# A change to a kernel

A Trainium2 kernel in Tile. Each change is traced through the code before it is run; then its result is given, and at the end why.

## The kernel

This version passes the check below.

~~~python
from contextlib import ExitStack, nullcontext
import concourse.bass as bass
import concourse.tile as tile
from concourse import mybir
from concourse.masks import make_identity
from concourse._compat import with_exitstack
F32 = mybir.dt.float32
BF16 = mybir.dt.bfloat16
AF = mybir.ActivationFunctionType
ALU = mybir.AluOpType
AX = mybir.AxisListType
P = 128
LN_EPS = 1e-5
Z_EPS = 1e-6
BLK = 16
@with_exitstack
def linear_attention_gated_by_fp4_ffn(
    ctx: ExitStack,
    tc: tile.TileContext,
    src: bass.AP,
    Wq: bass.AP,
    bq: bass.AP,
    Wk: bass.AP,
    bk: bass.AP,
    Wv: bass.AP,
    bv: bass.AP,
    Wo: bass.AP,
    bo: bass.AP,
    W1: bass.AP,
    b1: bass.AP,
    W2: bass.AP,
    b2: bass.AP,
    g1: bass.AP,
    be1: bass.AP,
    g2: bass.AP,
    be2: bass.AP,
    w_gate: bass.AP,
    w_up: bass.AP,
    w_down: bass.AP,
    out: bass.AP,
):
    nc = tc.nc
    B, S, D = src.shape
    HD = Wq.shape[1]
    DH = 64
    FF = W1.shape[1]
    I = w_gate.shape[0]
    ND = D // P
    NH = HD // P
    NF = FF // P
    NI = -(-I // P)
    TAIL = I - (NI - 1) * P
    IH = I // 2
    TB = 2
    T = TB * P
    NB = S // T
    NBLK = B * NB
    HALF = 512
    NSUB = 2 * NB
    const = ctx.enter_context(tc.tile_pool(name="const", bufs=1))
    batch = ctx.enter_context(tc.tile_pool(name="batch", bufs=2))
    work = ctx.enter_context(tc.tile_pool(name="work", bufs=2))
    small = ctx.enter_context(tc.tile_pool(name="small", bufs=4))
    dram = ctx.enter_context(tc.tile_pool(name="dram", bufs=2 * NB, space=bass.MemoryType.DRAM))
    ps = ctx.enter_context(tc.tile_pool(name="ps", bufs=4, space=bass.MemoryType.PSUM))
    pacc = ctx.enter_context(tc.tile_pool(name="pacc", bufs=2, space=bass.MemoryType.PSUM))
    def mm_tile(name):
        return ps.tile([P, 512], F32, tag="mm", name=name)
    def acc_tile(name, tag="acc"):
        return pacc.tile([P, 512], F32, tag=tag, name=name)
    def rows_of(dst, n):
        b, bi = divmod(n, NB)
        return dst[b, bi * T : (bi + 1) * T, :].rearrange("(p j) d -> p j d", j=TB)
    def mm(*args, **kw):
        return tc.keep_in_program_order(nc.tensor.matmul(*args, **kw))
    def tr(*args, **kw):
        return tc.keep_in_program_order(nc.tensor.transpose(*args, **kw))
    in_order = [True]
    class Ordered:
        def __init__(self, engine):
            self.engine = engine
        def __getattr__(self, name):
            op = getattr(self.engine, name)
            def call(*args, **kw):
                ins = op(*args, **kw)
                return tc.keep_in_program_order(ins) if in_order[0] else ins
            return call
    vector, scalar = Ordered(nc.vector), Ordered(nc.scalar)
    x_k = {}
    def load_x(n):
        x_k[n] = work.tile([P, TB, D], F32, tag="x_k", name=f"x_k_{n}")
        nc.sync.dma_start(x_k[n], rows_of(src, n))
    def load_when(dep, t, v, eng=nc.sync):
        if dep is not None:
            first = t[:1, 0, :1] if len(t.shape) == 3 else t[:1, :1]
            nc.gpsimd.tensor_copy(first, dep[:1, :1])
        eng.dma_start(t, v)
    def as_rows(v):
        return v.rearrange("(o f) -> o f", o=1).to_broadcast([P, v.shape[0]])
    load_x(0)
    wk_sb = const.tile([P, ND, HD], F32, name="wk_sb")
    wk_r = Wk.rearrange("(c p) f -> p c f", p=P)
    bk1 = const.tile([P, HD], F32, name="bk1")
    def load_wk(f, eng):
        fs = slice(f * HALF, (f + 1) * HALF)
        eng.dma_start(wk_sb[:, :, fs], wk_r[:, :, fs])
        eng.dma_start(bk1[:, fs], as_rows(bk[fs]))
    load_wk(0, nc.scalar)
    load_x(1)
    load_wk(1, nc.scalar)
    ident = const.tile([P, P], F32, name="ident")
    make_identity(nc, ident)
    warm = mm_tile("warm")
    for _ in range(24):
        tr(warm[:, :P], ident, ident)
    neg_half = const.tile([P, TB], F32, name="neg_half")
    nc.gpsimd.memset(neg_half, -0.5)
    neg_one = const.tile([P, 1], F32, name="neg_one")
    nc.gpsimd.memset(neg_one, -1.0)
    ones = const.tile([P, P], F32, name="ones")
    nc.gpsimd.memset(ones, 1.0)
    wq_sb = const.tile([P, ND, HD], F32, name="wq_sb")
    w1_sb = const.tile([P, ND, FF], F32, name="w1_sb")
    w2_sb = const.tile([P, NF, D], F32, name="w2_sb")
    row_tiles = {
        name: const.tile([P, 1, D], F32, name=f"{name}_r")
        for name in ("bo", "g1", "shift", "g2", "be2")
    }
    rows = {name: t.to_broadcast([P, TB, D]) for name, t in row_tiles.items()}
    def by_chunks(w):
        return w.rearrange("(c p) f -> p c f", p=P)
    def load_row(name, v, dep):
        load_when(dep, row_tiles[name][:, 0, :], as_rows(v))
    later = {
        0: [lambda dep: load_row("bo", bo, dep)],
        2: [lambda dep: load_when(dep, wq_sb, by_chunks(Wq))],
        3: [lambda dep: load_when(dep, w1_sb, by_chunks(W1))],
        4: [
            lambda dep: load_row("g1", g1, dep),
            lambda dep: load_row("shift", be1, dep),
            lambda dep: load_row("g2", g2, dep),
            lambda dep: load_row("be2", be2, dep),
        ],
        5: [lambda dep: load_when(dep, w2_sb, by_chunks(W2))],
    }
    cols = {}
    def add_b2(dep):
        b2_r = work.tile([P, D], F32, tag="s", name="b2_r", bufs=1)
        load_when(dep, b2_r, as_rows(b2))
        shift = row_tiles["shift"][:, 0, :]
        nc.gpsimd.tensor_tensor(shift, shift, b2_r, ALU.add)
    def small_constants():
        vs = (("bq", bq), ("b1", b1), ("bv", bv), ("g1", g1), ("be1", be1))
        n = sum(v.shape[0] // P for _, v in vs)
        brow = work.tile([n, P], F32, tag="z", name="brow", bufs=1)
        r = 0
        for name, v in vs:
            k = v.shape[0] // P
            nc.sync.dma_start(brow[r : r + k, :], v.rearrange("(c p) -> c p", p=P))
            cols[name] = (r, r + k)
            r += k
        yield
        pb = mm_tile("pb")
        tr(pb[:, :n], brow, ident[:n, :n])
        bcol = const.tile([P, n], F32, name="bcol")
        vector.tensor_copy(bcol, pb[:, :n])
        for name, (lo, hi) in cols.items():
            cols[name] = bcol[:, lo:hi]
        vector.tensor_scalar(cols["bq"], cols["bq"], 1.0, None, ALU.add)
        yield
    low = 1.5 * 2.0**22
    def fp4_scale(x, am, name):
        nb = x.shape[1]
        rs = small.tile([P, I // BLK], F32, tag="rs", name=f"rs_{name}")[:, :nb]
        vector.tensor_reduce(am, x, AX.X, ALU.max, apply_absolute_value=True)
        vector.tensor_scalar(am, am, -1.0 / 6.0, -1e-12, ALU.mult, ALU.min)
        vector.reciprocal(rs, am)
        return rs
    def fp4_grid(x, rs, y, out, name, issue=None):
        fp4_rounded(fp4_scaled(x, rs, y, name, issue), y, out)
    def fp4_scaled(x, rs, y, name, issue=None):
        nb = x.shape[1]
        m = work.tile([P, I // BLK, BLK], BF16, tag="ym", name=f"m_{name}")[:, :nb, :]
        vector.scalar_tensor_tensor(
            y, x, 1.0 - 2.0**-24, rs.unsqueeze(2).to_broadcast([P, nb, BLK]), ALU.mult, ALU.mult
        )
        with tc.issue_after(issue) if issue is not None else nullcontext():
            scalar.activation(m, y, AF.Abs, scale=2.0**22)
        return m
    def fp4_rounded(m, y, out):
        vector.scalar_tensor_tensor(y, m, low, y, ALU.max, ALU.add)
        for dst, lo, hi in out:
            vector.scalar_tensor_tensor(
                dst, m[:, lo:hi, :], low, y[:, lo:hi, :], ALU.max, ALU.subtract
            )
    def blocks(x):
        return x.rearrange("p (k e) -> p k e", e=BLK)
    wgu = const.tile([P, ND, 2 * I], F32, name="wgu")
    wd = const.tile([P, NI, D], F32, name="wd")
    nc.gpsimd.memset(wd[TAIL:, NI - 1, :], 0.0)
    NCH = NI + ND
    XBLK = NI * P // BLK
    grid = const.tile([P, NCH * TB, P], BF16, name="grid")
    scale = const.tile([P, NCH * P // BLK, TB], F32, name="scale")
    nc.gpsimd.memset(scale, 0.0)
    qT = const.tile([P, NCH, T], F32, name="qT")
    grid_h = grid[:, : NI * TB, :].rearrange("p (j c) f -> p j (c f)", j=TB)
    nc.gpsimd.memset(grid_h[:, :, I:], 0.0)
    grid_x = grid[:, NI * TB :, :].rearrange("p (c j) f -> p c j f", j=TB)
    def quantize_weight(w, n, name):
        am = small.tile([P, I // BLK], F32, tag="am", name=f"am_{name}")[:, : n // BLK]
        w3 = blocks(w[:, :n])
        rs = fp4_scale(w3, am, name)
        m = fp4_scaled(w3, rs, w3, name)
        yield
        fp4_rounded(m, w3, [(w3, 0, n // BLK)])
        vector.tensor_tensor(
            w3, w3, am.unsqueeze(2).to_broadcast([P, n // BLK, BLK]), ALU.mult
        )
        yield
    def quantize_gu(ks):
        w = work.tile([P, I], F32, tag="h", name=f"wgu_{ks[0]}")
        for i, k in enumerate(ks):
            lo, hi = k * P, (k + 1) * P
            cs = slice(i * D, (i + 1) * D)
            if hi <= I:
                nc.sync.dma_start(w[:, cs], w_gate[lo:hi, :])
            elif lo >= I:
                nc.sync.dma_start(w[:, cs], w_up[lo - I : hi - I, :])
            else:
                nc.sync.dma_start(w[: I - lo, cs], w_gate[lo:I, :])
                nc.sync.dma_start(w[I - lo :, cs], w_up[: hi - I, :])
        yield from quantize_weight(w, len(ks) * D, f"wgu_{ks[0]}")
        for i, k in enumerate(ks):
            pt = mm_tile(f"pwgu_{k}")
            for c in range(ND):
                lo = i * D + c * P
                tr(pt[:, c * P : (c + 1) * P], w[:, lo : lo + P], ident)
            scalar.copy(
                wgu[:, :, k * P : (k + 1) * P], pt[:, : ND * P].rearrange("p (c k) -> p c k", c=ND)
            )
        yield
    def load_down():
        w = work.tile([P, ND, I], F32, tag="big", name="w_down")
        nc.sync.dma_start(w, w_down.rearrange("(k p) i -> p k i", p=P))
        return w
    def quantize_down(w, k):
        yield from quantize_weight(w[:, k, :], I, f"wd_{k}")
        for i0 in range(0, NI, 4):
            n = min(4, NI - i0)
            pt = mm_tile(f"pwd_{k}_{i0}")
            for i in range(n):
                cols = slice((i0 + i) * P, min((i0 + i + 1) * P, I))
                wide = cols.stop - cols.start
                tr(pt[:wide, i * P : (i + 1) * P], w[:, k, cols], ident)
            for lo, hi, rows_ in ((0, n, P),) if i0 + n < NI else ((0, n - 1, P), (n - 1, n, TAIL)):
                scalar.copy(
                    wd[:rows_, i0 + lo : i0 + hi, k * P : (k + 1) * P],
                    pt[:rows_, lo * P : hi * P].rearrange("p (i t) -> p i t", t=P),
                )
        yield
    def stats(x, name, js=range(TB)):
        j0, j1 = js[0], js[-1] + 1
        mv = small.tile([P, TB, 2], F32, tag="mv", name=f"mv_{name}")
        rstd = small.tile([P, TB], F32, tag="rstd", name=f"rstd_{name}")
        for j in js:
            st = small.tile([P, 6], F32, tag="st", name=f"st_{name}_{j}")
            vector.bn_stats(st, x[:, j, :])
            vector.bn_aggr(mv[:, j, :], st)
        vector.tensor_scalar(rstd[:, j0:j1], mv[:, j0:j1, 1], LN_EPS, None, ALU.add)
        nc.gpsimd.tensor_tensor(rstd[:, j0:j1], rstd[:, j0:j1], neg_half[:, j0:j1], ALU.pow)
        return mv, rstd
    def normalize(dst, x, mv, rstd):
        for j in range(TB):
            vector.tensor_scalar(
                dst[:, j, :], x[:, j, :], mv[:, j, 0:1], rstd[:, j : j + 1],
                ALU.subtract, ALU.mult,
            )
    def transposes(x, name):
        pt = mm_tile(f"pt_{name}").rearrange("p (c t) -> p c t", c=ND)
        for c in range(ND):
            for j in range(TB):
                tr(
                    pt[:, c, j * P : (j + 1) * P], x[:, j, c * P : (c + 1) * P], ident
                )
        return pt
    xn_d, xnT_d = {}, {}
    keys = {}
    def keys_stats(n):
        if n not in x_k:
            load_x(n)
        return stats(x_k[n], f"0_{n}")
    def keys_norm(n, mv, rstd):
        xn = work.tile([P, TB, D], F32, tag="xn_k", name=f"xn_k_0_{n}", bufs=3)
        normalize(xn, x_k.pop(n), mv, rstd)
        xn_d[n] = dram.tile([P, TB, D], F32, tag="xn_d", name=f"xn_d_{n}")
        nc.sync.dma_start(xn_d[n], xn)
        return xn
    def keys_xnT(n, xn):
        xnT = work.tile([P, ND, T], F32, tag="xnT_k", name=f"xnT_k_0_{n}", bufs=3)
        scalar.copy(xnT, transposes(xn, f"k_{n}"))
        xnT_d[n] = dram.tile([P, ND, T], F32, tag="xnT_d", name=f"xnT_d_{n}")
        nc.sync.dma_start(xnT_d[n], xnT)
        return xnT
    def keys_in(b, sub):
        f, bi = divmod(sub, NB)
        n = b * NB + bi
        if f == 0:
            keys[b, sub] = [keys_norm(n, *keys_stats(n))]
        else:
            xn = work.tile([P, TB, D], F32, tag="xn_k", name=f"xn_k_1_{n}", bufs=3)
            xnT = work.tile([P, ND, T], F32, tag="xnT_k", name=f"xnT_k_1_{n}", bufs=3)
            keys[b, sub] = [xn, xnT]
            nc.sync.dma_start(xn, xn_d[n])
            nc.sync.dma_start(xnT, xnT_d[n])
    def keys_T(b, sub):
        f, bi = divmod(sub, NB)
        if f == 0:
            keys[b, sub].append(keys_xnT(b * NB + bi, keys[b, sub][0]))
    def key_sums(b, f, tag):
        keys[b, "acc", f] = batch.tile([P, HALF], F32, tag="kacc", name=f"kacc_{b}_{f}")
        keys[b, "pxk", f] = [acc_tile(f"pxk_{b}_{f}_{d}", tag) for d in range(ND)]
    def key_product(xnT, f, j, nm):
        fs = slice(f * HALF, (f + 1) * HALF)
        pk = mm_tile(f"pk_{nm}_{j}")
        for c in range(ND):
            mm(
                pk, xnT[:, c, j * P : (j + 1) * P], wk_sb[:, c, fs],
                start=c == 0, stop=c == ND - 1,
            )
        k1 = work.tile([P, HALF], F32, tag="q1", name=f"k1_{nm}_{j}", bufs=3)
        vector.tensor_tensor(k1, pk, bk1[:, fs], ALU.add)
        e = work.tile([P, HALF], F32, tag="e", name=f"ek_{nm}_{j}", bufs=3)
        scalar.activation(e, k1, AF.Exp, bias=neg_one)
        return k1, e
    def key_elu(b, f, k1, e, nm, first):
        kacc = keys[b, "acc", f]
        kk = work.tile([P, HALF], F32, tag="kk", name=f"kk_{nm}", bufs=3)
        ins = vector.scalar_tensor_tensor(kk, e, 1.0, k1, ALU.min, ALU.max)
        if first:
            nc.gpsimd.tensor_copy(kacc, kk)
        else:
            nc.gpsimd.tensor_tensor(kacc, kacc, kk, ALU.add)
        return kk, ins.ins
    def key_xk(b, f, xn, j, kk, first, last):
        for d in range(ND):
            mm(keys[b, "pxk", f][d], xn[:, j, d * P : (d + 1) * P], kk, start=first, stop=last)
    def keys_k(b, sub):
        f, bi = divmod(sub, NB)
        xn, xnT = keys[b, sub]
        if bi == 0:
            key_sums(b, f, "pxk")
        kks = []
        for j in range(TB):
            nm = f"{b}_{sub}"
            kk, ins = key_elu(
                b, f, *key_product(xnT, f, j, nm), f"{nm}_{j}", bi == 0 and j == 0
            )
            kks.append(kk)
        keys[b, sub].append(kks)
        return ins
    def keys_xk(b, sub):
        f, bi = divmod(sub, NB)
        xn, _, kks = keys.pop((b, sub))
        for j in range(TB):
            key_xk(b, f, xn, j, kks[j], bi == 0 and j == 0, bi == NB - 1 and j == TB - 1)
    kh, m_sb = {}, {}
    def m_of_half(b, f, dep=None, ahead=False):
        nm = f"{b}_{f}"
        fs = slice(f * HALF, (f + 1) * HALF)
        wv = batch.tile([P, ND, HALF], F32, tag="wv", name=f"wv_{nm}", bufs=1)
        load_when(dep, wv, by_chunks(Wv)[:, :, fs])
        wo = batch.tile([P, 4, D], F32, tag="wo", name=f"wo_{nm}", bufs=1)
        load_when(dep, wo, by_chunks(Wo)[:, 4 * f : 4 * f + 4, :])
        if ahead:
            yield
        if f == 0:
            kh[b] = batch.tile([P, NH, 32], F32, tag="kh", name=f"kh_{b}")
            nc.gpsimd.memset(kh[b], 0.0)
        m = m_sb[b, f] = batch.tile([P, 4, D], F32, tag="m", name=f"m_{nm}", bufs=3)
        kacc = keys.pop((b, "acc", f))
        pxk = keys.pop((b, "pxk", f))
        xk = batch.tile([P, ND, HALF], F32, tag="xk", name=f"xk_{nm}", bufs=1)
        for d in range(ND):
            scalar.copy(xk[:, d, :], pxk[d])
        pks = mm_tile(f"pks_{nm}")
        mm(pks[:1, :], ones[:, 0:1], kacc, start=True, stop=True)
        krow = small.tile([1, HALF], F32, tag="krow", name=f"krow_{nm}", bufs=1)
        scalar.copy(krow, pks[:1, :])
        k_d = dram.tile([1, HALF], F32, tag="k_d", name=f"k_d_{nm}", bufs=2)
        nc.sync.dma_start(k_d, krow)
        yield
        ksum = work.tile([P, 4, P], F32, tag="ksum", name=f"ksum_{nm}", bufs=1)
        nc.sync.dma_start(
            ksum, k_d.rearrange("o (c f) -> o c f", c=4).to_broadcast([P, 4, P])
        )
        own = work.tile([P, 4, P], F32, tag="kv", name=f"own_{nm}", bufs=1)
        kcol = small.tile([P, 4], F32, tag="kcol", name=f"kcol_{nm}")
        vector.tensor_tensor(own, ksum, ident.unsqueeze(1).to_broadcast([P, 4, P]), ALU.mult)
        vector.tensor_reduce(kcol, own, AX.X, ALU.add)
        for i in range(2):
            hs = slice(i * DH, (i + 1) * DH)
            r0 = 2 * f + i
            vector.tensor_copy(kh[b][hs, 4 * f : 4 * f + 4, r0], kcol[hs, :])
        yield
        pkv = mm_tile(f"pkv_{nm}")[:, : 4 * DH].rearrange("p (c f) -> p c f", c=4)
        kv = work.tile([P, 4, P], F32, tag="kv", name=f"kv_{nm}", bufs=1)
        nc.gpsimd.memset(kv, 0.0)
        for ci in range(4):
            for d in range(ND):
                for h in range(2):
                    cs = slice(ci * P + h * DH, ci * P + (h + 1) * DH)
                    mm(
                        pkv[h * DH : (h + 1) * DH, ci, :], wv[:, d, cs], xk[:, d, cs],
                        start=d == 0, stop=d == ND - 1,
                    )
        for ci in range(4):
            for h in range(2):
                hs = slice(h * DH, (h + 1) * DH)
                c = 4 * f + ci
                vector.scalar_tensor_tensor(
                    kv[hs, ci, hs], ksum[hs, ci, hs], cols["bv"][hs, c : c + 1],
                    pkv[hs, ci, :], ALU.mult, ALU.add,
                )
        yield
        for c2 in range(2):
            pm = mm_tile(f"pm_{nm}_{c2}").rearrange("p (c d) -> p c d", c=2)
            for ci in range(2):
                mm(
                    pm[:, ci, :], kv[:, 2 * c2 + ci, :], wo[:, 2 * c2 + ci, :],
                    start=True, stop=True,
                )
            scalar.copy(m[:, 2 * c2 : 2 * c2 + 2, :], pm)
        yield
    blk = {n: {} for n in range(NBLK)}
    def load_xn(n):
        blk[n]["xn"] = work.tile([P, TB, D], F32, tag="xn", name=f"xn_{n}", bufs=2)
        nc.sync.dma_start(blk[n]["xn"], xn_d[n])
    def load_xnT(n):
        blk[n]["xnT"] = work.tile([P, ND, T], F32, tag="xnT", name=f"xnT_{n}", bufs=1)
        nc.sync.dma_start(blk[n]["xnT"], xnT_d[n])
    def scales_x(n):
        x3 = blocks(blk[n]["xn"].rearrange("p j d -> p (j d)"))
        blk[n]["rs_x"] = fp4_scale(x3, scale[:, XBLK:, :].rearrange("p k j -> p j k"), f"x_{n}")
    def grid_of_x(n, issue=None):
        xn = blk[n]["xn"]
        y = work.tile([P, TB * D // BLK, BLK], F32, tag="y", name=f"y_{n}", bufs=1)
        per_j = D // BLK
        out = [
            (
                grid_x[:, :, j, :].rearrange("p c (k e) -> p c k e", e=BLK),
                j * per_j, (j + 1) * per_j,
            )
            for j in range(TB)
        ]
        fp4_grid(
            blocks(xn.rearrange("p j d -> p (j d)")), blk[n].pop("rs_x"), y, out, f"x_{n}", issue
        )
        nc.gpsimd.tensor_tensor(xn, xn, rows["bo"], ALU.add)
    def scales_h(n, j):
        blk[n]["rs_h", j] = fp4_scale(blocks(blk[n]["h"][j]), scale[:, : I // BLK, j], f"h_{n}_{j}")
    def grid_of_h(n, j, issue=None):
        h3 = blocks(blk[n]["h"][j])
        fp4_grid(
            h3, blk[n].pop(("rs_h", j)), h3, [(blocks(grid_h[:, j, :I]), 0, I // BLK)],
            f"h_{n}_{j}", issue,
        )
    gridT = {}
    def chunks_of(h, x):
        return slice(0 if h else NI, NCH if x else NI)
    def spread_scales(n, h, x):
        cs = chunks_of(h, x)
        wide = cs.stop - cs.start
        ptT = mm_tile(f"pscale_{n}")[:, :P]
        tr(ptT, scale.rearrange("p k j -> p (k j)"), ident)
        sT = work.tile([P, P], F32, tag="scaleT", name=f"scaleT_{n}", bufs=1)
        scalar.copy(sT, ptT)
        s_d = dram.tile([P, P], F32, tag="scale_d", name=f"scale_d_{n}", bufs=2)
        nc.sync.dma_start(s_d, sT)
        by_block = s_d.rearrange("(c k j) t -> k c (j t)", c=NCH, j=TB)
        for k in range(P // BLK):
            nc.sync.dma_start(
                qT[k * BLK : (k + 1) * BLK, cs, :],
                by_block[k : k + 1, cs, :].to_broadcast([BLK, wide, T]),
            )
    def grid_T(n, lo, hi):
        if n not in gridT:
            gridT[n] = work.tile([P, NCH * TB, P], BF16, tag="gridT", name=f"gridT_{n}", bufs=1)
        nc.sync.dma_start(
            gridT[n][:, lo:hi, :], grid[:, lo:hi, :].rearrange("p m f -> p (m f)"), transpose=True
        )
    def quantized_x(n):
        qx = qT[:, NI:, :]
        t = gridT[n][:, NI * TB :, :].rearrange("p (c j) t -> p c (j t)", j=TB)
        return vector.tensor_tensor(qx, qx, t, ALU.mult)
    def quantized_h(n, j):
        qh = qT[:, :NI, j * P : (j + 1) * P]
        return vector.tensor_tensor(qh, qh, gridT[n][:, j * NI : (j + 1) * NI, :], ALU.mult)
    def gate_up(n):
        blk[n]["h"] = []
        for j in range(TB):
            h = work.tile([P, I], F32, tag="h", name=f"h_{n}_{j}")
            blk[n]["h"].append(h)
            for i in range(2):
                halves = []
                for part in range(2):
                    pg = mm_tile(f"pg_{n}_{j}_{i}_{part}")[:, :IH]
                    lo = part * I + i * IH
                    for c in range(ND):
                        mm(
                            pg, qT[:, NI + c, j * P : (j + 1) * P], wgu[:, c, lo : lo + IH],
                            start=c == 0, stop=c == ND - 1,
                        )
                    halves.append(pg)
                    if part == 0:
                        yield
                hh = h[:, i * IH : (i + 1) * IH]
                scalar.activation(hh, halves[0], AF.Silu)
                ins = vector.tensor_tensor(hh, hh, halves[1], ALU.mult)
                if (j, i) == (1, 0):
                    blk[n]["late"] = ins.ins
                yield
    def down(n, j):
        if j == 0:
            blk[n]["pd"] = acc_tile(f"pd_{n}").rearrange("p (j d) -> p j d", j=TB)
        pd = blk[n]["pd"]
        for i in range(NI):
            mm(
                pd[:, j, :], qT[:, i, j * P : (j + 1) * P], wd[:, i, :], start=i == 0, stop=i == NI - 1
            )
        if j < TB - 1:
            return
        g = work.tile([P, TB, D], F32, tag="g", name=f"g_{n}")
        scalar.activation(g, pd, AF.Silu)
        o = work.tile([P, TB, D], F32, tag="o", name=f"o_{n}")
        x = work.tile([P, TB, D], F32, tag="x", name=f"x_{n}", bufs=1)
        nc.sync.dma_start(x, rows_of(src, n))
        nc.gpsimd.tensor_tensor(o, g, rows["be2"], ALU.mult)
        nc.gpsimd.tensor_tensor(o, o, x, ALU.add)
        nc.gpsimd.tensor_tensor(g, g, rows["g2"], ALU.mult)
        blk[n]["g"], blk[n]["o"] = g, o
    def q_of(n, first=None):
        xnT = blk[n].pop("xnT")
        zq = work.tile([P, NH, T], F32, tag="big", name=f"zq_{n}")
        blk[n]["zq"] = zq
        behind = None
        for cc in range(0, NH, 2):
            pq = mm_tile(f"pq_{n}_{cc}").rearrange("p (c t) -> p c t", c=2)
            q1 = work.tile([P, 2, T], F32, tag="q1", name=f"q1_{n}_{cc}", bufs=3)
            e = work.tile([P, 2, T], F32, tag="e", name=f"e_{n}_{cc}", bufs=3)
            for ci in range(2):
                c = cc + ci
                for d in range(ND):
                    mm(
                        pq[:, ci, :], wq_sb[:, d, c * P : (c + 1) * P], xnT[:, d, :],
                        start=d == 0, stop=d == ND - 1,
                    )
            for ci in range(2):
                c = cc + ci
                scalar.activation(
                    q1[:, ci, :], pq[:, ci, :], AF.Identity, bias=cols["bq"][:, c : c + 1]
                )
            scalar.activation(e, q1, AF.Exp, bias=neg_one)
            if first is not None and cc == 0:
                behind = first()
            with tc.issue_after(behind.ins) if behind is not None else nullcontext():
                vector.scalar_tensor_tensor(zq[:, cc : cc + 2, :], e, 1.0, q1, ALU.min, ALU.max)
    def sums(n, issue=None):
        zq = blk[n]["zq"]
        khb = kh[n // NB]
        pz = mm_tile(f"pz_{n}")[:, :T]
        for c in range(NH):
            qs = slice(32 * (c % 4), 32 * (c % 4) + 32)
            mm(pz[qs], khb[:, c, :], zq[:, c, :], start=c < 4, stop=c >= 4)
        z = work.tile([P, T], F32, tag="z", name=f"z_{n}", bufs=1)
        with tc.issue_after(issue) if issue is not None else nullcontext():
            vector.tensor_scalar(z, pz, Z_EPS, None, ALU.add)
        ins = vector.reciprocal(z, z)
        z_d = dram.tile([P, T], F32, tag="z_d", name=f"z_d_{n}", bufs=2)
        nc.sync.dma_start(z_d, z)
        zb = blk[n]["zb"] = work.tile([P, NH, T], F32, tag="zb", name=f"zb_{n}", bufs=1)
        by_row = z_d.rearrange("(q r) t -> r q t", q=4)
        for g in range(2):
            for i in range(2):
                nc.sync.dma_start(
                    zb[i * DH : (i + 1) * DH, 4 * g : 4 * g + 4, :],
                    by_row[2 * g + i : 2 * g + i + 1].to_broadcast([DH, 4, T]),
                )
        return ins
    def qz(n):
        zq, zb = blk[n]["zq"], blk[n].pop("zb")
        for g in range(2):
            cs = slice(4 * g, 4 * g + 4)
            vector.tensor_tensor(zq[:, cs, :], zq[:, cs, :], zb[:, cs, :], ALU.mult)
    def attention(n):
        zq = blk[n].pop("zq")
        m = [m_sb[n // NB, f] for f in range(2)]
        pa = acc_tile(f"pa_{n}").rearrange("p (j d) -> p j d", j=TB)
        for j in range(TB):
            for c in range(NH):
                mm(
                    pa[:, j, :], zq[:, c, j * P : (j + 1) * P], m[c // 4][:, c % 4, :],
                    start=c == 0, stop=c == NH - 1,
                )
        x1 = work.tile([P, TB, D], F32, tag="x1", name=f"x1_{n}")
        vector.tensor_tensor(x1, blk[n].pop("xn"), pa, ALU.add)
        mv, rstd = stats(x1, f"1_{n}")
        normalize(x1, x1, mv, rstd)
        blk[n]["x1"] = x1
    def x1_T(n):
        x1 = blk[n]["x1"]
        pt = transposes(x1, f"x1_{n}")
        x1T = work.tile([P, ND, T], F32, tag="x1T", name=f"x1T_{n}", bufs=1)
        for c in range(ND):
            ins = scalar.activation(
                x1T[:, c, :], pt[:, c, :], AF.Identity,
                bias=cols["be1"][:, c : c + 1], scale=cols["g1"][:, c : c + 1],
            )
        blk[n]["x1T"] = x1T
        blk[n]["act"] = ins.ins
        nc.gpsimd.tensor_tensor(x1, x1, rows["g1"], ALU.mult)
        nc.gpsimd.tensor_tensor(x1, x1, rows["shift"], ALU.add)
    def ffn_1(n, chunks=range(NF)):
        x1T = blk[n]["x1T"]
        if "hT" not in blk[n]:
            blk[n]["hT"] = work.tile([P, NF, T], F32, tag="big", name=f"hT_{n}")
        hT = blk[n]["hT"]
        for cc in chunks[::2]:
            pf = mm_tile(f"pf_{n}_{cc}").rearrange("p (c t) -> p c t", c=2)
            for ci in range(2):
                c = cc + ci
                for d in range(ND):
                    mm(
                        pf[:, ci, :], w1_sb[:, d, c * P : (c + 1) * P], x1T[:, d, :],
                        start=d == 0, stop=d == ND - 1,
                    )
            for ci in range(2):
                c = cc + ci
                scalar.activation(
                    hT[:, c, :], pf[:, ci, :], AF.Gelu, bias=cols["b1"][:, c : c + 1]
                )
    def ffn_2(n, j, chunks=range(NF)):
        if "py" not in blk[n]:
            blk[n]["py"] = acc_tile(f"py_{n}").rearrange("p (j d) -> p j d", j=TB)
        py, hT = blk[n]["py"], blk[n]["hT"]
        for c in chunks:
            mm(
                py[:, j, :], hT[:, c, j * P : (j + 1) * P], w2_sb[:, c, :],
                start=c == 0, stop=c == NF - 1,
            )
    def output(n, js=range(TB)):
        j0, j1 = js[0], js[-1] + 1
        g, o, x1, py = (blk[n][k] for k in ("g", "o", "x1", "py"))
        s = work.tile([P, TB, D], F32, tag="s", name=f"s_{n}_{j0}", bufs=1)
        vector.tensor_tensor(s[:, j0:j1, :], x1[:, j0:j1, :], py[:, j0:j1, :], ALU.add)
        mv, rstd = stats(s, f"2_{n}_{j0}", js)
        for j in js:
            vector.scalar_tensor_tensor(
                s[:, j, :], s[:, j, :], mv[:, j, 0:1], g[:, j, :], ALU.subtract, ALU.mult
            )
        for j in js:
            vector.scalar_tensor_tensor(
                o[:, j, :], s[:, j, :], rstd[:, j : j + 1], o[:, j, :], ALU.mult, ALU.add
            )
        nc.sync.dma_start(rows_of(out, n)[:, j0:j1, :], o[:, j0:j1, :])
    def step(gen, times=1):
        for _ in range(times):
            next(gen, None)
    gate = gate_up(0)
    constants = small_constants()
    xn = keys_norm(0, *keys_stats(0))
    for f in range(2):
        fs = slice(f * HALF, (f + 1) * HALF)
        nc.gpsimd.tensor_scalar(bk1[:, fs], bk1[:, fs], 1.0, None, ALU.add)
        key_sums(0, f, ("pxk", "acc")[f])
    xnT = keys_xnT(0, xn)
    ready = weight = iter(())
    for n in range(NB):
        more = n + 1 < NB
        tiles = [(f, j) for f in range(2) for j in range(TB)]
        k, kk = {}, {}
        def product(i):
            k[i] = key_product(xnT, *tiles[i], f"0_{n}_{tiles[i][0]}")
        def elu(i):
            f, j = tiles[i]
            kk[i], _ = key_elu(0, f, *k[i], f"0_{n}_{f}_{j}", n == 0 and j == 0)
        def onto_xn(i):
            f, j = tiles[i]
            key_xk(0, f, xn, j, kk[i], n == 0 and j == 0, not more and j == TB - 1)
        product(0)
        if more:
            st = keys_stats(n + 1)
        product(1)
        elu(0)
        product(2)
        dep = kk[0]
        elu(1)
        if not more:
            quantized_x(-1)
        if more:
            xn_next = keys_norm(n + 1, *st)
        elu(2)
        onto_xn(0)
        product(3)
        if 2 * n < 2 * I // P:
            weight = quantize_gu(range(2 * n, min(2 * n + 2, 2 * I // P)))
        elif n == 7:
            weight = quantize_down(w_down_sb, 0)
        step(weight)
        for load in later.get(n, ()):
            load(dep)
        onto_xn(1)
        step(ready)
        if n < 2:
            step(constants)
        onto_xn(2)
        elu(3)
        if more:
            xnT = keys_xnT(n + 1, xn_next)
        step(weight)
        onto_xn(3)
        ready = weight
        if n == 5:
            add_b2(dep)
            w_down_sb = load_down()
        if n == 6:
            load_xn(0)
            scales_x(0)
            spread_scales(-1, False, True)
            grid_of_x(0)
            grid_T(-1, NI * TB, NCH * TB)
            m_0 = m_of_half(0, 0, dep, ahead=True)
            step(m_0)
        if more:
            xn = xn_next
    load_xn(1)
    load_xnT(0)
    step(gate, 2)
    step(m_0)
    step(gate, 2)
    step(ready)
    weight = quantize_down(w_down_sb, 1)
    step(weight)
    step(m_0)
    step(gate)
    step(m_0)
    step(gate)
    m_half = m_of_half(0, 1)
    step(m_half)
    step(weight)
    step(gate, 9)
    step(m_0)
    step(weight)
    in_order[0] = False
    for sub in range(2):
        keys_in(1, sub)
    for j in range(TB):
        scales_h(0, j)
    scales_x(1)
    spread_scales(0, True, True)
    for j in range(TB):
        grid_of_h(0, j)
    grid_of_x(1)
    grid_T(0, 0, NCH * TB)
    last = NBLK - 1
    for n in range(NBLK):
        b, bi = divmod(n, NB)
        subs = (2 * bi, 2 * bi + 1) if b + 1 < B else ()
        if n < last:
            gate = gate_up(n + 1)
        for sub in subs:
            keys_T(b + 1, sub)
        if subs:
            step(m_half)
            q_of(n)
            load_xnT(n + 1)
            kk_ins = keys_k(b + 1, subs[0])
            with tc.issue_after(kk_ins):
                ins = quantized_x(n)
            with tc.issue_after(sums(n, ins.ins).ins):
                for j in range(TB):
                    quantized_h(n, j)
            step(m_half)
            keys_xk(b + 1, subs[0])
            step(gate, 9)
            step(m_half)
            down(n, 0)
            down(n, 1)
        elif n < last:
            def values():
                quantized_h(n, 0)
                return quantized_x(n)
            step(m_half)
            q_of(n, values)
            quantized_h(n, 1)
            load_xnT(n + 1)
            down(n, 0)
            sums(n)
            step(m_half)
            step(gate, 9)
            step(m_half)
            down(n, 1)
        else:
            for j in range(TB):
                quantized_h(n, j)
                down(n, j)
        with tc.issue_after(blk[n + 1]["late"]) if n < last else nullcontext():
            qz(n)
        if subs:
            keys_k(b + 1, subs[1])
        elif n > 0:
            ffn_2(n - 1, 0, range(NF // 2))
        attention(n)
        if n + 2 < NBLK:
            load_xn(n + 2)
        if subs:
            keys_xk(b + 1, subs[1])
            if subs[1] % NB == NB - 1:
                m_half = m_of_half(b + 1, subs[1] // NB)
                step(m_half)
        bn, bin_ = divmod(n + 1, NB)
        next_subs = (2 * bin_, 2 * bin_ + 1) if bn + 1 < B else ()
        for sub in next_subs if n > 0 else ():
            keys_in(bn + 1, sub)
        if n > 0:
            ffn_2(n - 1, 0, range(0 if subs else NF // 2, NF))
            ffn_2(n - 1, 1, range(NF // 2))
        more = n + 1 < NBLK, n + 2 < NBLK
        if more[0]:
            for j in range(TB):
                scales_h(n + 1, j)
            if more[1]:
                scales_x(n + 2)
        for sub in next_subs if n == 0 else ():
            keys_in(bn + 1, sub)
        x1_T(n)
        half_way = NF // 2 if subs else 3 * NF // 4
        if n > 0:
            ffn_2(n - 1, 1, range(NF // 2, half_way))
        if more[0]:
            spread_scales(n + 1, *more)
        if n > 0:
            ffn_2(n - 1, 1, range(half_way, NF))
        if more[0]:
            grid_of_h(n + 1, 0)
            grid_T(n + 1, 0, NI)
            grid_of_h(n + 1, 1, blk[n]["act"])
            if more[1]:
                grid_of_x(n + 2, blk[n]["act"])
            grid_T(n + 1, NI, (NCH if more[1] else NI) * TB)
        if n > 0:
            output(n - 1)
        if n + 1 == last:
            q_of(last)
            ffn_1(n, range(NF // 2))
            sums(last)
            ffn_1(n, range(NF // 2, NF))
        else:
            ffn_1(n)
    for j in range(TB):
        ffn_2(last, j)
        output(last, [j])
_INS = [
    "L0_attn_src",
    "L0_attn_Wq", "L0_attn_bq", "L0_attn_Wk", "L0_attn_bk", "L0_attn_Wv", "L0_attn_bv",
    "L0_attn_Wo", "L0_attn_bo", "L0_attn_W1", "L0_attn_b1", "L0_attn_W2", "L0_attn_b2",
    "L0_attn_g1", "L0_attn_be1", "L0_attn_g2", "L0_attn_be2",
    "L0_ffn_w_gate", "L0_ffn_w_up", "L0_ffn_w_down",
]
_OUTS = [((4, 2048, 256), "float32")]
def kernel(**inputs):
    import numpy as _np
    import concourse.bacc as _bacc
    import concourse.tile as _tile
    from concourse import mybir as _mybir
    from concourse.bass_utils import run_bass_kernel_spmd as _run
    nc = _bacc.Bacc("TRN2", target_bir_lowering=False, num_devices=1)
    arrays, args = {}, []
    for name in _INS:
        a = _np.ascontiguousarray(inputs[name])
        arrays[f"in_{name}_dram"] = a
        args.append(nc.dram_tensor(f"in_{name}_dram", a.shape, _mybir.dt.from_np(a.dtype), kind="ExternalInput").ap())
    for i, (shape, dtype) in enumerate(_OUTS):
        dt = _mybir.dt.from_np(_np.dtype(dtype))
        args.append(nc.dram_tensor(f"out_{i}_dram", shape, dt, kind="ExternalOutput").ap())
    with _tile.TileContext(nc) as tc:
        linear_attention_gated_by_fp4_ffn(tc, *args)
    r = _run(nc, [arrays], core_ids=[0])
    got = tuple(r.results[0][f"out_{i}_dram"] for i in range(len(_OUTS)))
    return got[0]
~~~

## The check

Each version is built for the chip and then run in the instruction-level simulator with its race detector on. The run must end, and the outputs must be finite and agree with the reference within bounds. A version can fail by a data race, a semaphore race, a deadlock, NaN or inf, wrong values, a read of memory that it has not written, or a refusal by the build. The simulator fills memory that was never written with NaN and refuses most reads of bytes that still belong to an earlier tile. Tile gives a tile its slot at its first write; tiles of one tag take their slots in the order in which the code first writes them, while other ready work may be reordered; a deadlock over slots is found when the kernel is built. The race detector takes semaphore waits and drains, with what follows from them, as order. Queue order serves between TensorE's matmuls and transposes, except in the row-tile case below; on another engine it does not order a compute instruction's write after an earlier compute instruction's read, whatever the distance. It also counts as data races, when nothing orders them, two engines on one PSUM bank and 32-partition quadrant, reads included; two matmuls from different row tiles of one tiling mode into one bank and quadrant; and two Pool instructions in which different Q7 cores both read or both write the same 16 partitions, the cores being counted from each operand's start partition. A wait on an engine's compute instruction covers its earlier compute instructions. Most reads of SBUF or PSUM bytes last written under another tensor's name are refused, padding included.

## Change 1, to the kernel above

~~~diff
--- before.py
+++ after.py
@@ -385,7 +385,7 @@
             scalar.copy(xk[:, d, :], pxk[d])
         pks = mm_tile(f"pks_{nm}")
         mm(pks[:1, :], ones[:, 0:1], kacc, start=True, stop=True)
-        krow = small.tile([1, HALF], F32, tag="krow", name=f"krow_{nm}", bufs=1)
+        krow = work.tile([P, HALF], F32, tag="kv", name=f"krow_{nm}", bufs=1)[:1, :]
         scalar.copy(krow, pks[:1, :])
         k_d = dram.tile([1, HALF], F32, tag="k_d", name=f"k_d_{nm}", bufs=2)
         nc.sync.dma_start(k_d, krow)
@@ -695,8 +695,6 @@
         product(2)
         dep = kk[0]
         elu(1)
-        if not more:
-            quantized_x(-1)
         if more:
             xn_next = keys_norm(n + 1, *st)
         elu(2)
@@ -704,8 +702,6 @@
         product(3)
         if 2 * n < 2 * I // P:
             weight = quantize_gu(range(2 * n, min(2 * n + 2, 2 * I // P)))
-        elif n == 7:
-            weight = quantize_down(w_down_sb, 0)
         step(weight)
         for load in later.get(n, ()):
             load(dep)
@@ -715,6 +711,8 @@
             step(constants)
         onto_xn(2)
         elu(3)
+        if not more:
+            quantized_x(-1)
         if more:
             xnT = keys_xnT(n + 1, xn_next)
         step(weight)
@@ -735,22 +733,23 @@
             xn = xn_next
     load_xn(1)
     load_xnT(0)
+    down_0, down_1 = (quantize_down(w_down_sb, k) for k in range(ND))
+    step(down_0)
     step(gate, 2)
     step(m_0)
+    step(down_0)
     step(gate, 2)
-    step(ready)
-    weight = quantize_down(w_down_sb, 1)
-    step(weight)
     step(m_0)
+    step(down_1)
+    step(down_0)
     step(gate)
     step(m_0)
+    step(down_1)
     step(gate)
     m_half = m_of_half(0, 1)
     step(m_half)
-    step(weight)
     step(gate, 9)
     step(m_0)
-    step(weight)
     in_order[0] = False
     for sub in range(2):
         keys_in(1, sub)
@@ -773,6 +772,7 @@
         if subs:
             step(m_half)
             q_of(n)
+            step(down_1)
             load_xnT(n + 1)
             kk_ins = keys_k(b + 1, subs[0])
             with tc.issue_after(kk_ins):
~~~

### Trace

**Step 1. Hunks in order.**
- Hunk 1: `krow` leaves pool `small`, tag `krow`. It becomes row 0 of a `[P, HALF]` F32 tile in `work`, tag `kv`, `bufs=1`, the tag that `own` and `kv` also use.
- Hunks 2 and 4: `quantized_x(-1)` at n = 7 moves from after `elu(1)` to after `elu(3)`.
- Hunk 3: at n = 7 `quantize_down(w_down_sb, 0)` is no longer started.
- Hunk 5: `down_0` and `down_1` are made after the first loop, with their steps interleaved with `gate` and `m_0`. `step(ready)` and the old `weight` steps go.
- Hunk 6: `step(down_1)` after `q_of(n)` in the `if subs` branch.

**Step 2. Hunk 1, shape and space.** HALF = 512, so `krow` is 2048 bytes per partition. `own` and `kv` are `[P, 4, P]` F32, also 2048 bytes, so the slot does not grow. `scalar.copy(krow, pks[:1, :])` reads PSUM and writes SBUF on partition 0, which is legal for ScalarE. The DMA reads only `krow`, 1 × 512, which the copy wrote in full. Nothing unwritten is read.

**Step 3. Hunk 1, one generator alone.** First writes under `kv` within one `m_of_half` go `krow` (ScalarE), `own` (VectorE), `kv` (GpSimd memset). `krow` is done when the DMA to `k_d` has read it. `own` is done at `vector.tensor_reduce(kcol, own, ...)`. `kv` is done only when the last `pm` matmul, in the fifth section, has read it. Within a single generator each release precedes the next first write, so the chain runs.

**Step 4. Two generators overlapping.** Does any `krow` come before the preceding `kv` has been read? Count the steps of `m_0`, which has `ahead=True`:
- n = 6: step 1, the loads.
- After the loop, `step(m_0)` 2: `krow_0_0`.
- `step(m_0)` 3: `own_0_0`.
- `step(m_0)` 4: `kv_0_0` written, memset and four chunks.
- Then `m_half = m_of_half(0, 1)` and `step(m_half)`. With `ahead=False` this runs to the yield after `k_d`, so it contains `scalar.copy(krow, pks[:1, :])` for `krow_0_1`.
- Then `step(gate, 9)`, and only then `step(m_0)` 5, the `pm_0_0` matmuls that read `kv_0_0`.

So `krow_0_1` needs the single `kv` slot while `kv_0_0` is still awaiting its readers, which stand later in the code. In the earlier version `krow` had its own slot, whose previous tile was finished by then.

**Step 5. Can reordering let the readers run first?** The copy goes through `scalar = Ordered(nc.scalar)`, and `in_order[0] = False` comes only after `step(m_0)` 5. Thus the copy and every later ScalarE instruction of this stretch are under `keep_in_program_order`. The matmuls likewise, through `mm`. A blocked ScalarE copy does not by itself block TensorE, so the question is whether TensorE can reach the last `pm` matmul without ScalarE.

**Step 6. PSUM slots on that path.** Tag `mm` in `ps` has four slots. Remaining gate steps: `gate_up(0)` has 4 (j, i) pairs with two yields each, eight in all. The steps before are 2 + 2 + 1 + 1 = 6, so `step(gate, 9)` issues only the pair (1, 1), two tiles. TensorE order with the new `mm` tiles, from `m_half` on:
1. `pks_0_1`, freed by the `krow_0_1` copy.
2. `pg_0_1_1_0`, freed by `scalar.activation(hh, halves[0], AF.Silu)`.
3. `pg_0_1_1_1`, freed by the VectorE product, which reads `hh` after that Silu.
4. `pm_0_0_0`, freed by `scalar.copy(m[:, 0:2, :], pm)`.
5. `pm_0_0_1`, freed by the second `scalar.copy`.

All frees of tiles 1 to 4 are the `krow_0_1` copy itself or come behind it in ScalarE order. Earlier `mm` tiles can all be free, and that is the most favourable case: four slots hold tiles 1 to 4, and tile 5 finds none.

**Step 7. The cycle closed.** `pm_0_0_1` is written by matmuls reading `kv[:, 2, :]` and `kv[:, 3, :]`. So `kv_0_0` is released only after tile 5 has a slot. Tile 5 needs a release of tiles 1 to 4. Each release needs the `krow_0_1` copy. That copy needs the `kv` slot, held by `kv_0_0`. The cycle involves only program-ordered instructions and slots, so no other ready work opens it.

Could the copy be placed elsewhere in the tag order? No: tiles of one tag are first written in code order, and `krow_0_1` follows `kv_0_0`. Could `acc` slots help? No, `pm` and `pg` use `mm_tile`.

**Step 8. Other shared slots at the same point.** `xk_0_1` and `wv_0_1` wait for `pkv_0_0` matmuls, which belong to `m_0` step 4 and precede. `wo_0_1` waits for the same `pm` matmuls, but its writer is `nc.sync.dma_start`, not kept in order, and nothing in the stretch up to `step(m_0)` 5 uses `wo_0_1`. That wait closes without ScalarE, which is what sets it apart from `krow`.

**Step 9. Hunks 2 to 4.** `quantized_x(-1)` still precedes the first `step(gate, 2)`, whose matmuls read `qT[:, NI:]`. With scale columns NCH·P/16·TB = 128, NCH is 8 and NI is 6. At n = 7 `weight` is an exhausted `quantize_gu` generator, so stepping it and later dropping `step(ready)` lose nothing: its transposes were already issued at n = 6.

**Step 10. Hunks 5 and 6.** `down_0` gets three steps: scale, round, transposes. `down_1` gets two, then its third in trip n = 0 after `q_of(0)`, before `down(0, 0)` reads `wd[:, i, :]`. Later trips step an exhausted generator through `next(gen, None)`. `w_down` shares tag `big` with `zq_0` in two slots, and `hT_0` comes after the third step. No fault shows here.

**Step 11. Weighing.** The moved weight work holds up. The merged `kv` tag puts a ScalarE write waiting on matmuls that need that same ScalarE queue to free PSUM slots. The fault lies in slot allocation, so the build is expected to report a deadlock before any value is computed.

Verdict before the run: it deadlocks (chance of passing: 4 in 100).

### Result

The version deadlocked.

~~~text
DeadlockException: Deadlock detected!
Tile kh_2_5518 (needed by I-5519, InstMemset from kernel.py::379) is waiting for a slot of tag 'kh' of pool 'batch' (bufs=2); all of that tag's slots are held by kh_0_952, kh_1_2540.
Tile x_1_1714 (needed by I-1715, InstDMACopy from kernel.py::537) is waiting for a slot of tag 'x' of pool 'work' (bufs=1); all of that tag's slots are held by x_0_1369.
Tile xnT_1_1233 (needed by I-1234, InstDMACopy from kernel.py::441) is waiting for a slot of tag 'xnT' of pool 'work' (bufs=1); all of that tag's slots are held by xnT_0_933.
Tile xn_2_1427 (needed by I-1428, InstDMACopy from kernel.py::438) is waiting for a slot of tag 'xn' of pool 'work' (bufs=2); all of that tag's slots are held by xn_0_846, xn_1_931.
Tile wo_0_1_1043 (needed by I-1044, InstDMACopy from kernel.py::97) is waiting for a slot of tag 'wo' of pool 'batch' (bufs=1); all of that tag's slots are held by wo_0_0_879.
Tile x_k_12_1778 (needed by I-1779, InstDMACopy from kernel.py::92) is waiting for a slot of tag 'x_k' of pool 'work' (bufs=2); all of that tag's slots are held by x_k_10_1445, x_k_11_1462.
Tile wv_1_0_2536 (needed by I-2537, InstDMACopy from kernel.py::97) is waiting for a slot of tag 'wv' of pool 'batch' (bufs=1); all of that tag's slots are held by wv_0_1_1041.
Tile krow_0_1_1051 (needed by I-1052, InstTensorCopy from kernel.py::85) is waiting for a slot of tag 'kv' of pool 'work' (bufs=1); all of that tag's slots are held by kv_0_0_1007.
Tile pm_0_0_1_1067 (needed by I-1068, InstMatmult from kernel.py::75) is waiting for a slot of tag 'mm' of pool 'ps' (bufs=4); all of that tag's slots are held by pg_0_1_1_0_1055, pg_0_1_1_1_1058, pks_0_1_1049, pm_0_0_0_1063.
If the tiles on a line above must be live at the same time, raise bufs= for their tag or give some of them another tag.
  line 886, in kernel: with _tile.TileContext(nc) as tc:
~~~

## Trying a fix

Steps 4 to 7 found it: `krow_0_1_1051` waits for tag `kv`, held by `kv_0_0_1007`, and `pm_0_0_1_1067` for tag `mm`, held by `pks_0_1_1049`, both `pg_0_1_1` tiles and `pm_0_0_0_1063`. Tag `ksum`, equally large, has its last reader in `m_0` step 4, before `krow_0_1`.

~~~diff
--- before.py
+++ after.py
@@ -386,5 +386,5 @@
         pks = mm_tile(f"pks_{nm}")
         mm(pks[:1, :], ones[:, 0:1], kacc, start=True, stop=True)
-        krow = work.tile([P, HALF], F32, tag="kv", name=f"krow_{nm}", bufs=1)[:1, :]
+        krow = work.tile([P, HALF], F32, tag="ksum", name=f"krow_{nm}", bufs=1)[:1, :]
         scalar.copy(krow, pks[:1, :])
         k_d = dram.tile([1, HALF], F32, tag="k_d", name=f"k_d_{nm}", bufs=2)
~~~

First writes under `ksum` become `krow_0_0`, `ksum_0_0`, `krow_0_1`, `ksum_0_1`. Each `ksum` load already follows the store that reads its `krow`, and the products reading `ksum_0_0` precede `krow_0_1` in code, so the cycle opens. Both tiles take 2048 bytes per partition, so no space is added. Later halves run one after another. The remaining risk is a fault hidden in the moved weight steps, chiefly the third step of `down_1`, whose order looks sound. Chance of passing: 86 in 100.

The patched version passed the check.

The run confirms that `krow` under `ksum` lets the build finish and the check pass, though the patched version was not run on a chip. The patch cures the fault for the check and keeps the change's removal of the separate `krow` slot. In exchange, `krow_0_1` waits for the readers of `ksum_0_0`. The moved weight hunks passed with it and were not tested alone.

## Why change 1 failed

A tile's first write waits until the previous holder of its only slot is released, so that holder's last reader must be able to run without the new write. This follows from Tile's slots and from `bufs=1`, with `Ordered` and `mm` keeping the code's order on ScalarE and TensorE. Before the change, `krow` had its own tag, whose earlier tile was free once its DMA to `k_d` had read it.

On a chip. The build stops while the instructions are being ordered, so no program exists and nothing reaches a chip.

The trace in hindsight. Steps 4 to 7 decided it: the step count, the program order on ScalarE and the count of `mm` slots. The gate count recounts: eight yields, six spent, so only the pair (1, 1) remains.

One clause of Step 8 is false: the `wo_0_1` wait does not close without ScalarE, since by Steps 6 and 7 the last `pm` tile needs an `mm` slot that ScalarE work frees. What sets `wo_0_1` apart from `krow_0_1` is that no instruction those matmuls depend on needs it. Its line in the message therefore likely follows from the cycle.

Steps 9 and 10 on the moved weight work agree with the patched version, which keeps those hunks and passes. Step 9 derived NCH = 8 and NI = 6 from the 128-wide scale transpose, since the weight shapes are not printed.

To carry over. When a tile moves onto a tag shared by interleaved generators, find the last reader of the tile whose slot it takes, and check whether that reader can run before the new write. It cannot where, as here, it needs PSUM slots freed only behind that write on an engine kept in program order.
